# A change to a kernel

A Trainium2 kernel in Tile for eight cores. Each change is traced through the code before it is run; then its result is given, and at the end why.

## The reference

~~~python
import numpy as np
import jax
import jax.numpy as jnp
def _softmax(x, axis=-1):
    return jax.nn.softmax(x, axis=axis)
def _gelu(x):
    return jax.nn.gelu(x, approximate=True)
def _silu(x):
    return jax.nn.silu(x)
def _sigmoid(x):
    return jax.nn.sigmoid(x)
def _layernorm(x, axis=-1, eps=1e-05):
    m = jnp.mean(x, axis=axis, keepdims=True)
    v = jnp.var(x, axis=axis, keepdims=True)
    return (x - m) / jnp.sqrt(v + eps)
def _scatter_add(tgt, idx, src, axis=0):
    return tgt.at[idx].add(src)
def _segment_sum(src, seg, n):
    return jax.ops.segment_sum(src, seg, n)
kernel_name = 'mk_prb_d1_jaxref_r8_fe87ec'
def setup_float32(seed: int=0):
    np.random.seed(seed)
    _w = jnp.asarray
    def _L0_attn_setup():
        import jax, jax.numpy as jnp
        import numpy as np
        B, L, D, H, W = (2, 128, 128, 16, 64)
        DH = D // H
        key = jax.random.key(0)
        ks = jax.random.split(key, 7)
        scale = 0.02
        return {'x': jax.random.normal(ks[0], (B, L, D), dtype=jnp.float32), 'Wq': jax.random.normal(ks[1], (D, D), dtype=jnp.float32) * scale, 'Wk': jax.random.normal(ks[2], (D, D), dtype=jnp.float32) * scale, 'Wv': jax.random.normal(ks[3], (D, D), dtype=jnp.float32) * scale, 'Wo': jax.random.normal(ks[4], (D, D), dtype=jnp.float32) * scale, 'last_k_init': jax.random.normal(ks[5], (W - 1, H, DH), dtype=jnp.float32), 'last_v_init': jax.random.normal(ks[6], (W - 1, H, DH), dtype=jnp.float32)}
    _L0_attn_in = _L0_attn_setup()
    def _L0_ffn_setup():
        import jax, jax.numpy as jnp
        import numpy as np
        E = 32
        H = 128
        I = 64
        G = 8
        TKG = 4
        TOPK = 8
        NSH = 2
        SCALE = 2.5
        key = jax.random.key(0)
        ks = jax.random.split(key, 10)
        s = 0.02
        return {'hidden_states': jax.random.normal(ks[0], (2, 128, H), jnp.float32), 'gate_w': jax.random.normal(ks[1], (E, H), jnp.float32) * s, 'gate_bias': jax.random.normal(ks[2], (E,), jnp.float32) * s, 'w_gate': jax.random.normal(ks[3], (E, I, H), jnp.float32) * s, 'w_up': jax.random.normal(ks[4], (E, I, H), jnp.float32) * s, 'w_down': jax.random.normal(ks[5], (E, H, I), jnp.float32) * s, 'sh_gate': jax.random.normal(ks[6], (I * NSH, H), jnp.float32) * s, 'sh_up': jax.random.normal(ks[7], (I * NSH, H), jnp.float32) * s, 'sh_down': jax.random.normal(ks[8], (H, I * NSH), jnp.float32) * s}
    _L0_ffn_in = _L0_ffn_setup()
    _d = {'L0_attn_x': _L0_attn_in['x'], 'L0_attn_Wq': _L0_attn_in['Wq'], 'L0_attn_Wk': _L0_attn_in['Wk'], 'L0_attn_Wv': _L0_attn_in['Wv'], 'L0_attn_Wo': _L0_attn_in['Wo'], 'L0_attn_last_k_init': _L0_attn_in['last_k_init'], 'L0_attn_last_v_init': _L0_attn_in['last_v_init'], 'L0_ffn_gate_w': _L0_ffn_in['gate_w'], 'L0_ffn_gate_bias': _L0_ffn_in['gate_bias'], 'L0_ffn_w_gate': _L0_ffn_in['w_gate'], 'L0_ffn_w_up': _L0_ffn_in['w_up'], 'L0_ffn_w_down': _L0_ffn_in['w_down'], 'L0_ffn_sh_gate': _L0_ffn_in['sh_gate'], 'L0_ffn_sh_up': _L0_ffn_in['sh_up'], 'L0_ffn_sh_down': _L0_ffn_in['sh_down']}
    _x0 = _d['L0_attn_x']
    _d['L0_attn_x'] = jax.random.normal(jax.random.fold_in(jax.random.key(0), 1), (32, 256, 128), dtype=_x0.dtype)
    del _x0
    return _d
def reference_float32(L0_attn_x, L0_attn_Wq, L0_attn_Wk, L0_attn_Wv, L0_attn_Wo, L0_attn_last_k_init, L0_attn_last_v_init, L0_ffn_gate_w, L0_ffn_gate_bias, L0_ffn_w_gate, L0_ffn_w_up, L0_ffn_w_down, L0_ffn_sh_gate, L0_ffn_sh_up, L0_ffn_sh_down):
    def _L0_attn_ref(x, Wq, Wk, Wv, Wo, last_k_init, last_v_init):
        import jax, jax.numpy as jnp
        import numpy as np
        B, L, D, H, W = (2, 128, 128, 16, 64)
        DH = D // H
        b, l, d = x.shape
        w1, h, dh = last_k_init.shape
        w = w1 + 1
        q = (x @ Wq.T).reshape(b, l, h, dh)
        k = (x @ Wk.T).reshape(b, l, h, dh)
        v = (x @ Wv.T).reshape(b, l, h, dh)
        last_k = jnp.broadcast_to(last_k_init[None], (b, w1, h, dh))
        last_v = jnp.broadcast_to(last_v_init[None], (b, w1, h, dh))
        k_pad = jnp.concatenate([last_k, k], axis=1)
        v_pad = jnp.concatenate([last_v, v], axis=1)
        idx = jnp.arange(l)[:, None] + jnp.arange(w)[None, :]
        k_win = k_pad[:, idx]
        v_win = v_pad[:, idx]
        scores = jnp.einsum('blhd,blwhd->blwh', q, k_win) * dh ** (-0.5)
        attn = jax.nn.softmax(scores, axis=2)
        out = jnp.einsum('blwh,blwhd->blhd', attn, v_win).reshape(b, l, d)
        return out @ Wo.T
    def _L0_ffn_ref(hidden_states, gate_w, gate_bias, w_gate, w_up, w_down, sh_gate, sh_up, sh_down):
        import jax, jax.numpy as jnp
        import numpy as np
        E = 32
        H = 128
        I = 64
        G = 8
        TKG = 4
        TOPK = 8
        NSH = 2
        SCALE = 2.5
        B, S, Hd = hidden_states.shape
        h = hidden_states.reshape(-1, Hd)
        logits = h.astype(jnp.float32) @ gate_w.T
        scores = jax.nn.sigmoid(logits)
        sc = scores + gate_bias
        grp = sc.reshape(-1, G, E // G)
        group_scores = jax.lax.top_k(grp, 2)[0].sum(-1)
        gidx = jax.lax.top_k(group_scores, TKG)[1]
        gmask = jnp.sum(jax.nn.one_hot(gidx, G, dtype=sc.dtype), axis=1)
        smask = jnp.repeat(gmask, E // G, axis=1)
        masked = jnp.where(smask > 0, sc, jnp.zeros_like(sc))
        tki = jax.lax.top_k(masked, TOPK)[1]
        tkw = jnp.take_along_axis(scores, tki, axis=1)
        tkw = tkw / (tkw.sum(-1, keepdims=True) + 1e-20)
        tkw = tkw * SCALE
        combine = (jax.nn.one_hot(tki, E, dtype=tkw.dtype) * tkw[..., None]).sum(1)
        g = jax.nn.silu(jnp.einsum('th,eih->tei', h, w_gate))
        u = jnp.einsum('th,eih->tei', h, w_up)
        routed = jnp.einsum('tei,ehi->th', g * u * combine[:, :, None], w_down)
        sg = jax.nn.silu(h @ sh_gate.T)
        shared = sg * (h @ sh_up.T) @ sh_down.T
        return (routed + shared).reshape(B, S, Hd)
    x = L0_attn_x
    xn = _layernorm(x, axis=-1)
    x = x + _L0_attn_ref(xn, L0_attn_Wq, L0_attn_Wk, L0_attn_Wv, L0_attn_Wo, L0_attn_last_k_init, L0_attn_last_v_init) + _L0_ffn_ref(xn, L0_ffn_gate_w, L0_ffn_gate_bias, L0_ffn_w_gate, L0_ffn_w_up, L0_ffn_w_down, L0_ffn_sh_gate, L0_ffn_sh_up, L0_ffn_sh_down)
    return x
_drawn_inputs = setup_float32
def setup_float32(seed=0):
    import zlib
    import numpy as np
    out = dict(_drawn_inputs(seed))
    spreads = {}
    factors = {'L0_attn_Wq': 8.0,
     'L0_attn_Wk': 8.0,
     'L0_attn_Wv': 8.0,
     'L0_attn_Wo': 4.646,
     'L0_attn_last_k_init': 8.0,
     'L0_attn_last_v_init': 5.649,
     'L0_ffn_gate_w': 8.0,
     'L0_ffn_gate_bias': 8.0,
     'L0_ffn_w_gate': 8.0,
     'L0_ffn_w_up': 8.0,
     'L0_ffn_w_down': 8.0,
     'L0_ffn_sh_gate': 8.0,
     'L0_ffn_sh_up': 8.0,
     'L0_ffn_sh_down': 8.0}
    for name, (base, spread) in spreads.items():
        noise = np.random.default_rng([zlib.crc32(name.encode()), seed]).standard_normal(out[name].shape)
        drawn = base * np.exp(spread * noise) if base else spread * noise
        out[name] = jnp.asarray(drawn.astype(out[name].dtype))
    for name, factor in factors.items():
        out[name] = (out[name] * factor).astype(out[name].dtype)
    return out
def setup_inputs():
    return {k: jnp.asarray(v).astype(jnp.bfloat16) for k, v in setup_float32(0).items()}
def reference(**inputs):
    out = reference_float32(**{k: v.astype(jnp.float32) for k, v in inputs.items()})
    return jax.tree.map(lambda v: v.astype(jnp.bfloat16), out)
~~~

## The kernel

This version passes the check below.

~~~python
import concourse.bass as bass
import concourse.tile as tile
from concourse import mybir
BF = mybir.dt.bfloat16
F32 = mybir.dt.float32
ALU = mybir.AluOpType
ACTF = mybir.ActivationFunctionType
AX = mybir.AxisListType
def input_shard_spec():
    return {"L0_attn_x": (("core_a", "core_b", "hbm"), None, None)}
def kernel(tc, ins, outs):
    nc = tc.nc
    x = ins["L0_attn_x"]
    out = outs[0]
    with tc.sbuf_pool(name="const", bufs=1) as cp, tc.sbuf_pool(name="big", bufs=1) as bp, \
            tc.sbuf_pool(name="work", bufs=1) as wk, tc.psum_pool(name="ps", bufs=1) as pp:
        def bank(tag, bufs, name=None, dt=F32):
            return pp.tile([128, 512 if dt == F32 else 1024], dt, name=name or tag, tag=tag, bufs=bufs)
        G = lambda dt=F32: bank("g", 4, dt=dt)
        x_sb = bp.tile([128, 4, 2, 128], BF, name="x_sb")
        xv = x.rearrange("s (p two) d -> p s two d", two=2)
        w4 = bp.tile([128, 4, 128], BF, name="w4")
        gw = cp.tile([32, 128], BF, name="gw")
        wgT = bp.tile([128, 2176], BF, name="wgT")
        wuT = bp.tile([128, 2176], BF, name="wuT")
        wdT = bp.tile([128, 2176], BF, name="wdT")
        wd = bp.tile([128, 2176], BF, name="wd")
        kini = cp.tile([64, 128], BF, name="kini")
        vini = cp.tile([64, 128], BF, name="vini")
        nc.vector.memset(kini[:], 0.0)
        nc.vector.memset(vini[:], 0.0)
        gb = cp.tile([128, 32], BF, name="gb")
        nc.sync.dma_start(out=x_sb[:, 0:2], in_=xv[:, 0:2])
        nc.scalar.dma_start(out=x_sb[:, 2:4], in_=xv[:, 2:4])
        for i, nme in enumerate(("L0_attn_Wq", "L0_attn_Wk")):
            nc.sync.dma_start(out=w4[:, i], in_=ins[nme][:, :])
        nc.sync.dma_start(out=gw[:], in_=ins["L0_ffn_gate_w"][:, :])
        nc.sync.dma_start_transpose(out=wgT[:, 0:2048], in_=ins["L0_ffn_w_gate"].rearrange("e i h -> (e i) h"))
        nc.sync.dma_start(out=kini[1:64, :], in_=ins["L0_attn_last_k_init"].rearrange("w h d -> w (h d)"))
        for i, nme in ((2, "L0_attn_Wv"), (3, "L0_attn_Wo")):
            nc.sync.dma_start(out=w4[:, i], in_=ins[nme][:, :])
        nc.sync.dma_start(out=vini[1:64, :], in_=ins["L0_attn_last_v_init"].rearrange("w h d -> w (h d)"))
        nc.sync.dma_start(out=gb[:], in_=ins["L0_ffn_gate_bias"][:].partition_broadcast(128))
        nc.sync.dma_start_transpose(out=wgT[:, 2048:2176], in_=ins["L0_ffn_sh_gate"][:, :])
        nc.sync.dma_start_transpose(out=wuT[:, 0:2048], in_=ins["L0_ffn_w_up"].rearrange("e i h -> (e i) h"))
        nc.sync.dma_start_transpose(out=wuT[:, 2048:2176], in_=ins["L0_ffn_sh_up"][:, :])
        nc.sync.dma_start(out=wd[:, 0:2048].rearrange("h (e i) -> h e i", e=32), in_=ins["L0_ffn_w_down"].rearrange("e h i -> h e i"))
        nc.sync.dma_start(out=wd[:, 2048:2176], in_=ins["L0_ffn_sh_down"][:, :])
        def wchunk(w, k):
            return w[:, k:2048:16] if k < 16 else w[:, 2048:2176]
        def dchunk(k):
            return wd[:, k:2048:16] if k < 16 else wd[:, 2048:2176]
        pe_order = tc.manual_schedule(engines={mybir.EngineType.PE, mybir.EngineType.DVE, mybir.EngineType.Pool, mybir.EngineType.Activation})
        pe_order.__enter__()
        ones = cp.tile([128, 128], F32, name="ones")
        nc.gpsimd.memset(ones[:], 1.0)
        identf = cp.tile([128, 128], F32, name="identf")
        nc.gpsimd.affine_select(out=identf[:], in_=ones[:], pattern=[[-1, 128]], compare_op=ALU.is_equal, fill=0.0, base=0, channel_multiplier=1)
        mhalf = cp.tile([128, 8], F32, name="mhalf")
        nc.gpsimd.memset(mhalf[:], -0.5)
        ident = cp.tile([128, 128], BF, name="ident")
        nc.vector.tensor_copy(ident[:], identf[:])
        hm = cp.tile([128, 4], F32, name="hm")
        nc.vector.tensor_reduce(out=hm[:], in_=identf[:].rearrange("p (j h d) -> p h j d", j=4, h=4), axis=AX.XY, op=ALU.add)
        nc.vector.tensor_scalar_mul(hm[:], hm[:], 8.0 ** -0.5)
        rep4 = cp.tile([32, 32, 4], BF, name="rep4")
        nc.vector.tensor_copy(rep4[:], ident[0:32, 0:32].unsqueeze(2).to_broadcast([32, 32, 4]))
        bd16 = cp.tile([128, 16], BF, name="bd16")
        with nc.allow_low_precision("exact 0/1 sums"):
            nc.vector.tensor_reduce(out=bd16[:], in_=identf[:].rearrange("p (g d) -> p g d", d=8), axis=AX.X, op=ALU.add)
        nbd16 = cp.tile([128, 16], BF, name="nbd16")
        nc.vector.tensor_scalar_mul(nbd16[:], bd16[:], -1.0)
        isel = cp.tile([128, 32], BF, name="isel")
        with nc.allow_low_precision("exact 0/1 sums"):
            nc.vector.tensor_reduce(out=isel[:], in_=identf[:].rearrange("p (g i) -> p i g", i=32), axis=AX.X, op=ALU.add)
        rsel = cp.tile([128, 2, 4, 32], BF, name="rsel")
        nc.gpsimd.tensor_copy(rsel[:], ident[:, 0:64].rearrange("p (a i) -> p a i", a=2).unsqueeze(2).to_broadcast([128, 2, 4, 32]))
        warm = cp.tile([1, 8], F32, name="warm")
        nc.gpsimd.memset(warm[:], 0.0)
        nc.scalar.activation(out=warm[:], in_=warm[:], func=ACTF.Silu)
        zer = cp.tile([128, 128], F32, name="zer")
        nc.gpsimd.memset(zer[:], 0.0)
        am0 = cp.tile([128, 128], F32, name="am0")
        amask = cp.tile([128, 128], BF, name="amask")
        for hf in range(2):
            ps = slice(64 * hf, 64 * hf + 64)
            nc.gpsimd.affine_select(out=am0[ps], in_=zer[ps], pattern=[[1, 128]], compare_op=ALU.is_ge, fill=-1e30, base=-1, channel_multiplier=-1)
            nc.gpsimd.affine_select(out=amask[ps], in_=am0[ps], pattern=[[-1, 128]], compare_op=ALU.is_ge, fill=-1e30, base=64, channel_multiplier=1)
        one_r = cp.tile([1, 128], BF, name="one_r")
        xT = bp.tile([128, 4, 128, 2], BF, name="xT")
        xTl = bp.tile([128, 4, 128, 2], BF, name="xTl")
        xTf = xT[:].rearrange("h s p two -> h (s p two)")
        kT = bp.tile([128, 4, 320], BF, name="kT")
        qT = bp.tile([128, 1024], BF, name="qT")
        qbd = bp.tile([128, 4, 1024], BF, name="qbd")
        V4 = bp.tile([128, 16, 544], BF, name="V4")
        V4d = V4[:].rearrange("p b (h x) -> p b h x", x=136)[:, :, :, 0:128].rearrange("p b h (j y) -> p b h j y", y=32)[:, :, :, :, 0:8]
        OT = bp.tile([128, 4, 128, 2], BF, name="OT")
        wT4 = bp.tile([128, 4, 128], BF, name="wT4")
        gwT = cp.tile([128, 32], BF, name="gwT")
        cbc = bp.tile([128, 1024], BF, name="cbc")
        negm = bp.tile([128, 2, 2, 128], BF, name="negm")
        nmx = bp.tile([128, 4, 4, 4, 64], BF, name="nmx")
        oneb = cp.tile([128, 128], BF, name="oneb")
        nc.vector.memset(negm[:].bitcast(F32), 0.0)
        def wtrans(dst, chunk, k0, k1, copy, t):
            for k in range(k0, k1):
                nc.tensor.transpose(t[:, 128 * (k - k0):128 * (k - k0) + 128], chunk(k), ident[:])
            copy(dst[:, 128 * k0:128 * k1], t[:, 0:128 * (k1 - k0)])
        act_copy = lambda o, i: nc.scalar.copy(out=o, in_=i)
        dve_copy = lambda o, i: nc.vector.tensor_copy(o, i)
        def warm_pe(n):
            t = bank("acc", 1)
            for _ in range(n):
                nc.tensor.matmul(t[:], ident[:], ident[:].unsqueeze(1).to_broadcast([128, 4, 128]), start=True, stop=True)
        for q in range(3):
            nc.scalar.activation(out=V4[:, 4 * q:4 * q + 4].rearrange("p a b -> p (a b)").bitcast(F32), in_=zer[:, 0:1].to_broadcast([128, 1088]), func=ACTF.Copy)
        st = wk.tile([128, 8, 6], F32, name="st")
        mv = wk.tile([128, 8, 2], F32, name="mv")
        xn8 = x_sb[:].rearrange("p s two d -> p (s two) d")
        xf = wk.tile([128, 8, 128], F32, name="xf")
        rstd = wk.tile([128, 8], F32, name="rstd")
        nbias = wk.tile([128, 8], F32, name="nbias")
        for half in range(2):
            sl = slice(4 * half, 4 * half + 4)
            for n in range(4 * half, 4 * half + 4):
                nc.vector.bn_stats(out=st[:, n], in_=xn8[:, n])
            for n in range(4 * half, 4 * half + 4):
                nc.vector.bn_aggr(out=mv[:, n], in_=st[:, n])
            nc.vector.tensor_scalar_add(mv[:, sl, 1], mv[:, sl, 1], 1e-5)
            with tc.high_priority():
                nc.gpsimd.tensor_tensor(out=rstd[:, sl], in0=mv[:, sl, 1], in1=mhalf[:, 0:4], op=ALU.pow)
        warm_pe(7)
        tp = bank("u", 2, dt=BF)
        for i in range(2):
            nc.tensor.transpose(tp[:, 128 * i:128 * i + 128], w4[:, i], ident[:])
        nc.tensor.transpose(tp[:, 512:544], gw[:], ident[0:32, 0:32])
        def wvo():
            t = bank("u", 2, dt=BF)
            for i in range(2):
                nc.tensor.transpose(t[:, 128 * i:128 * i + 128], w4[:, 2 + i], ident[:])
            nc.scalar.copy(out=wT4[:, 2:4].rearrange("p a b -> p (a b)"), in_=t[:, 0:256])
            yield
        warm_pe(5)
        xpss = []
        for half in range(2):
            sl = slice(4 * half, 4 * half + 4)
            xps = G()
            xpss.append(xps)
            with tc.high_priority():
                nc.vector.scalar_tensor_tensor(out=nbias[:, sl], in0=mv[:, sl, 0], scalar=-1.0, in1=rstd[:, sl], op0=ALU.mult, op1=ALU.mult)
                for n in (0, 1, 2, 3):
                    n += 4 * half
                    if half or n % 2:
                        nc.vector.tensor_scalar(out=xf[:, n], in0=xn8[:, n], scalar1=rstd[:, n:n + 1], scalar2=nbias[:, n:n + 1], op0=ALU.mult, op1=ALU.add)
                    else:
                        nc.scalar.activation(out=xf[:, n], in_=xn8[:, n], func=ACTF.Identity, scale=rstd[:, n:n + 1], bias=nbias[:, n:n + 1])
                    nc.tensor.transpose(xps[:, 128 * (n % 4):128 * (n % 4) + 128], xf[:, n], identf[:])
                src = xps[:].rearrange("h (s two p) -> h s p two", s=2, two=2)
                nc.scalar.copy(out=xT[:, 2 * half:2 * half + 2], in_=src)
            if half == 0:
                nc.vector.tensor_copy(wT4[:, 0:2].rearrange("p a b -> p (a b)"), tp[:, 0:256])
                nc.vector.tensor_copy(gwT[:], tp[:, 512:544])
        nc.gpsimd.memset(V4[:, 12:16].bitcast(F32), 0.0)
        osel = cp.tile([128, 4, 4, 32], BF, name="osel")
        nc.gpsimd.affine_select(out=osel[:], in_=ones[:, 0:32].unsqueeze(1).unsqueeze(1).to_broadcast([128, 4, 4, 32]), pattern=[[-8, 4], [-1, 4], [1, 32]], compare_op=ALU.is_equal, fill=0.0, base=0, channel_multiplier=0)
        irow = cp.tile([128, 16, 8], BF, name="irow")
        nc.gpsimd.memset(irow[:], 0.0)
        nc.gpsimd.memset(irow[:, :, 4:8], 1.0)
        icol = cp.tile([128, 64], BF, name="icol")
        nc.gpsimd.memset(icol[:], 0.0)
        nc.gpsimd.memset(icol[0:1, :], 1.0)
        nc.gpsimd.memset(oneb[:], 1.0)
        nc.gpsimd.memset(one_r[:], 1.0)
        nc.gpsimd.tensor_copy(V4d[0:64, 0:16:4], vini[:].rearrange("p (j h d) -> p h j d", j=4, h=4).unsqueeze(1).to_broadcast([64, 4, 4, 4, 8]))
        esel = cp.tile([128, 4, 16, 8], BF, name="esel")
        m8 = cp.tile([128, 8], F32, name="m8")
        hse = cp.tile([128, 4, 64], BF, name="hse")
        nc.gpsimd.tensor_copy(hse[:], isel[:, 0:4].unsqueeze(2).to_broadcast([128, 4, 64]))
        hse = hse[:].rearrange("p h q -> p (h q)")
        band = cp.tile([128, 2, 128], BF, name="band")
        def low():
            for half in range(2):
                src = xpss[half][:].rearrange("h (s two p) -> h s p two", s=2, two=2)
                nc.vector.tensor_tensor(out=xTl[:, 2 * half:2 * half + 2], in0=src, in1=xT[:, 2 * half:2 * half + 2], op=ALU.subtract)
                yield
            nc.vector.tensor_reduce(out=m8[:], in_=identf[:].rearrange("p (g d) -> p d g", d=8), axis=AX.X, op=ALU.add)
        lo = low()
        def qk(i, half):
            cs = slice(512 * half, 512 * half + 512)
            mm = bank("u", 2) if half else G()
            nc.tensor.matmul(mm[:], wT4[:, i], xTf[:, cs], start=True, stop=True)
            if i == 0:
                nc.vector.tensor_copy(qT[:, cs], mm[:])
            else:
                nc.scalar.copy(out=kT[:, 2 * half:2 * half + 2, 64:320], in_=mm[:].rearrange("p (s t) -> p s t", s=2))
        sls = {}
        def gate(c, k):
            g_ps = G()
            nc.tensor.matmul(g_ps[:], wchunk(wgT, k), xTf[:, 512 * c:512 * c + 512], start=True, stop=True)
            sl = wk.tile([128, 512], BF, name="sl", bufs=34)
            nc.scalar.activation(out=sl[:], in_=g_ps[:], func=ACTF.Silu)
            sls[c, k] = sl
        next(lo)
        qk(0, 0)
        qk(1, 0)
        qk(0, 1)
        qk(1, 1)
        tk = bank("u", 2, dt=BF)
        nc.tensor.transpose(tk[:, 0:64], kini[:], ident[0:64, 0:64])
        nc.scalar.copy(out=kT[:, :, 0:64], in_=tk[:, 0:64].unsqueeze(1).to_broadcast([128, 4, 64]))
        sq = wk.tile([128, 3, 1024], BF, name="sq")
        def qblock(h0, h1):
            for h in range(h0, h1):
                nc.vector.tensor_scalar_mul(qbd[:, h, :], qT[:], hm[:, h:h + 1])
        qblock(0, 4)
        next(lo)
        nc.vector.tensor_tensor(out=sq[:, 0], in0=qT[:], in1=qT[:], op=ALU.mult)
        nc.vector.tensor_tensor(out=sq[:, 1].rearrange("p (s t) -> p s t", s=4), in0=kT[:, :, 64:320], in1=kT[:, :, 64:320], op=ALU.mult)
        nc.gpsimd.tensor_tensor(out=sq[:, 2].rearrange("p (s t) -> p s t", s=4), in0=kT[:, :, 64:320], in1=qT[:].rearrange("p (s t) -> p s t", s=4), op=ALU.mult)
        sg = wk.tile([128, 8, 32], F32, name="sg")
        def logits():
            lg = bank("u", 2)
            for n in range(8):
                s, two = n // 2, n % 2
                nc.tensor.matmul(lg[:, 32 * n:32 * n + 32], xT[:, s, :, two], gwT[:], start=True, stop=False)
                nc.tensor.matmul(lg[:, 32 * n:32 * n + 32], xTl[:, s, :, two], gwT[:], start=False, stop=True)
            nc.scalar.activation(out=sg[:].rearrange("p n e -> p (n e)"), in_=lg[:, 0:256], func=ACTF.Tanh, scale=0.5)
            yield
        def route1():
            nc.gpsimd.tensor_scalar(out=sg[:], in0=sg[:], scalar1=0.5, scalar2=0.5, op0=ALU.mult, op1=ALU.add)
            sc = wk.tile([128, 8, 32], F32, name="sc")
            nc.gpsimd.tensor_tensor(out=sc[:], in0=sg[:], in1=gb[:].unsqueeze(1).to_broadcast([128, 8, 32]), op=ALU.add)
            s5 = sc[:].rearrange("p n (g a b) -> p (n g) a b", g=8, a=2)
            pmx = wk.tile([128, 64, 2], F32, name="pmx")
            psm = wk.tile([128, 64, 2], F32, name="psm")
            nc.vector.tensor_tensor(out=pmx[:], in0=s5[:, :, :, 0], in1=s5[:, :, :, 1], op=ALU.max)
            nc.gpsimd.tensor_tensor(out=psm[:], in0=s5[:, :, :, 0], in1=s5[:, :, :, 1], op=ALU.add)
            gs = wk.tile([128, 64], F32, name="gs")
            gs2 = wk.tile([128, 64], F32, name="gs2")
            nc.gpsimd.tensor_tensor(out=gs[:], in0=pmx[:, :, 0], in1=pmx[:, :, 1], op=ALU.add)
            nc.vector.tensor_tensor(out=gs2[:], in0=psm[:, :, 0], in1=psm[:, :, 1], op=ALU.max)
            nc.vector.tensor_tensor(out=gs[:], in0=gs[:], in1=gs2[:], op=ALU.max)
            yield
            g8 = wk.tile([128, 8, 8], F32, name="g8")
            gr = wk.tile([128, 8, 8], F32, name="gr")
            for n in range(8):
                nc.vector.max(out=g8[:, n], in_=gs[:, 8 * n:8 * n + 8])
            nc.vector.memset(g8[:, :, 4:8], 3e38)
            for n in range(8):
                nc.vector.match_replace(out=gr[:, n], in_to_replace=g8[:, n], in_values=gs[:, 8 * n:8 * n + 8], imm_value=-3e38)
            yield
            gm = wk.tile([128, 64], F32, name="gm")
            nc.vector.tensor_scalar(out=gm[:], in0=gr[:].rearrange("p a b -> p (a b)"), scalar1=-3e38, scalar2=None, op0=ALU.is_equal)
            mk = wk.tile([128, 8, 32], F32, name="mk")
            nc.vector.tensor_tensor(out=mk[:].rearrange("p n (g a) -> p (n g) a", a=4), in0=sc[:].rearrange("p n (g a) -> p (n g) a", a=4), in1=gm[:].unsqueeze(2).to_broadcast([128, 64, 4]), op=ALU.mult)
            t8 = wk.tile([128, 8, 8], F32, name="t8")
            mr = wk.tile([128, 8, 32], F32, name="mr")
            for n in range(8):
                nc.vector.max(out=t8[:, n], in_=mk[:, n])
            yield
            for n in range(8):
                nc.vector.match_replace(out=mr[:, n], in_to_replace=t8[:, n], in_values=mk[:, n], imm_value=-3e38)
            yield
            wv = wk.tile([128, 8, 32], F32, name="wv")
            nc.vector.scalar_tensor_tensor(out=wv[:], in0=mr[:], scalar=-3e38, in1=sg[:], op0=ALU.is_equal, op1=ALU.mult)
            ws = wk.tile([128, 8], F32, name="ws")
            nc.vector.tensor_reduce(out=ws[:], in_=wv[:], axis=AX.X, op=ALU.add)
            nc.vector.tensor_scalar(out=ws[:], in0=ws[:], scalar1=1e-20, scalar2=0.4, op0=ALU.add, op1=ALU.mult)
            nc.vector.reciprocal(ws[:], ws[:])
            cb = wk.tile([128, 8, 32, 4], BF, name="cb")
            for half in range(2):
                hs = slice(4 * half, 4 * half + 4)
                nc.gpsimd.tensor_tensor(out=cb[:, hs], in0=wv[:, hs].unsqueeze(3).to_broadcast([128, 4, 32, 4]), in1=ws[:, hs].unsqueeze(2).unsqueeze(3).to_broadcast([128, 4, 32, 4]), op=ALU.mult)
            route.append(cb)
            yield
        route = []
        def route2():
            cb = route[0]
            for half in range(2):
                tpc = bank("acc", 1, dt=BF)
                for n in range(4):
                    nc.tensor.transpose(tpc[:, 128 * n:128 * n + 128], cb[:, 4 * half + n].rearrange("p e a -> p (e a)"), ident[:])
                nc.scalar.copy(out=cbc[:, 512 * half:512 * half + 512].rearrange("e (s p two) -> e s p two", s=2, two=2), in_=tpc[:, 0:512].rearrange("e (s two p) -> e s p two", s=2, two=2))
                yield
        bad = wk.tile([1, 1], mybir.dt.int32, name="bad")
        def shift():
            bn = bank("u", 2)
            for i in range(3):
                for n in range(8):
                    nc.tensor.matmul(bn[:, 128 * i + 16 * n:128 * i + 16 * n + 16], sq[:, i, 128 * n:128 * n + 128], (nbd16 if i == 2 else bd16)[:], start=True, stop=True)
            nm = wk.tile([128, 3, 16], BF, name="nm")
            nc.vector.tensor_reduce(out=nm[:], in_=bn[:, 0:384].rearrange("p (i n g) -> p i g n", i=3, n=8), axis=AX.X, op=ALU.max)
            yield
            t = bank("u", 2, dt=BF)
            for i in range(3):
                nc.tensor.transpose(t[0:16, 128 * i:128 * i + 128], nm[:, i], ident[:])
            hx = wk.tile([16, 3], BF, name="hx")
            nc.vector.tensor_reduce(out=hx[:], in_=t[0:16, 0:384].rearrange("p (i n) -> p i n", i=3), axis=AX.X, op=ALU.max)
            nc.vector.tensor_tensor(out=hx[:, 0:1], in0=hx[:, 0:1], in1=hx[:, 1:2], op=ALU.mult)
            yield
            t2 = bank("u", 2, dt=BF)
            for i in range(2):
                nc.tensor.transpose(t2[0:1, 16 * i:16 * i + 16], hx[:, 2 * i:2 * i + 1], ident[0:16, 0:16])
            b1 = wk.tile([1, 2], F32, name="b1")
            nc.vector.tensor_reduce(out=b1[:], in_=t2[0:1, 0:32].rearrange("p (i n) -> p i n", i=2), axis=AX.X, op=ALU.max)
            nb = wk.tile([1, 1], F32, name="nb")
            nc.vector.tensor_scalar(out=nb[:], in0=b1[:, 0:1], scalar1=-1.05 / 1440.0, scalar2=21.0, op0=ALU.mult, op1=ALU.add)
            nbb = wk.tile([1, 1], BF, name="nbb")
            nc.vector.tensor_scalar(out=nbb[:], in0=nb[:], scalar1=0.0, scalar2=200.0, op0=ALU.min, op1=ALU.add)
            nc.vector.scalar_tensor_tensor(out=nb[:], in0=b1[:, 1:2], scalar=8.0 ** -0.5, in1=nbb[:], op0=ALU.mult, op1=ALU.subtract)
            nc.vector.tensor_scalar(out=bad[:], in0=nb[:], scalar1=-1e9, scalar2=None, op0=ALU.is_gt)
            yield
            t3 = bank("u", 2)
            nc.tensor.matmul(t3[:, 0:1], one_r[:], nbb[:], start=True, stop=True)
            ncol = wk.tile([128, 1], F32, name="ncol")
            nc.vector.tensor_copy(ncol[:], t3[:, 0:1])
            for b in range(1, 4):
                nc.vector.tensor_scalar(out=nmx[:, b].rearrange("p s h q -> p s (h q)"), in0=hse.unsqueeze(1).to_broadcast([128, 4, 256]), scalar1=ncol[:, 0:1], scalar2=None, op0=ALU.mult)
            mb = bank("u", 2)
            for a in range(2):
                nc.tensor.matmul(mb[:, 128 * a:128 * a + 128], rsel[:, a].rearrange("p g i -> p (g i)"), amask[:], start=True, stop=True)
            nc.vector.tensor_copy(band[:], mb[:, 0:256].rearrange("p (a r) -> p a r", a=2))
            yield
        def maxpath(b, sp, spare=False):
            if isinstance(b, int):
                qs = lambda js, h, s: qbd[js, h, 256 * s + 64 * b:256 * s + 64 * b + 64]
                ks = lambda js, s: kT[js, s, 64 * b:64 * b + 128]
            else:
                qc = wk.tile([128, 4, 2, 64], BF, name="qc")
                kc = wk.tile([128, 2, 128], BF, name="kc")
                for hf in range(2):
                    nc.vector.tensor_copy(qc[:, :, hf], qbd[:, :, bass.ds(64 * b + 256 * (2 * sp + hf), 64)])
                    nc.vector.tensor_copy(kc[:, hf], kT[:, 2 * sp + hf, bass.ds(64 * b, 128)])
                qs = lambda js, h, s: qc[js, h, s % 2]
                ks = lambda js, s: kc[js, s % 2]
            for jp in range(2):
                ms = {}
                for j in (2 * jp, 2 * jp + 1):
                    ms[j] = bank("u", 2) if j < 2 or not spare else bank(("acc", "o")[j - 2], 1)
                    nc.tensor.matmul(ms[j][:], ident[:], amask[:].unsqueeze(1).to_broadcast([128, 4, 128]), start=True, stop=False, skip_group_check=True)
                for h in range(4):
                    for hf in range(2):
                        for j in ms:
                            js = slice(32 * j, 32 * j + 32)
                            s = 2 * sp + hf
                            nc.tensor.matmul(ms[j][64 * hf:64 * hf + 64, 128 * h:128 * h + 128], qs(js, h, s), ks(js, s), start=False, stop=True, skip_group_check=True)
                for j in ms:
                    nc.vector.tensor_reduce(out=negm[:, 0 if isinstance(b, int) else 1, sp, 32 * j:32 * j + 4], in_=ms[j][:].rearrange("p (h r) -> p h r", h=4), axis=AX.X, op=ALU.max, negate=True)
                yield
            t = bank("u", 2, dt=BF)
            nc.tensor.transpose(t[:, 0:128], negm[:, 0 if isinstance(b, int) else 1, sp], ident[:])
            for hf in range(2):
                nc.vector.tensor_tensor(out=nmx[:, b, 2 * sp + hf] if isinstance(b, int) else nmx[:, bass.ds(b, 1), 2 * sp + hf].rearrange("p o h q -> p (o h) q"), in0=t[:, 64 * hf:64 * hf + 64].unsqueeze(1).to_broadcast([128, 4, 64]), in1=isel[:, 0:4].unsqueeze(2).to_broadcast([128, 4, 64]), op=ALU.mult)
            yield
        def vseq(s):
            mm = bank("u", 2)
            for b in range(4):
                lo = 256 * s + 64 * (b - 1)
                if b == 0:
                    nc.tensor.matmul(mm[64:128, 0:128], xTf[:, 256 * s:256 * s + 64], wT4[:, 2], start=True, stop=True)
                else:
                    nc.tensor.matmul(mm[:, 128 * b:128 * b + 128], xTf[:, lo:lo + 128], wT4[:, 2], start=True, stop=True)
            m4 = mm[:].rearrange("p (b j h d) -> p b h j d", b=4, j=4, h=4)
            nc.scalar.copy(out=V4d[64:128, 4 * s], in_=m4[64:128, 0])
            nc.scalar.copy(out=V4d[:, 4 * s + 1:4 * s + 4], in_=m4[:, 1:4])
            yield
        def wtrans_g(tag, *a):
            wtrans(*a, bank(tag, 1, dt=BF))
            yield
        o_of = {}
        def scores(s, pair):
            sps = [G() for j in range(4)]
            for a in range(2):
                for j in range(4):
                    r = slice(32 * j, 32 * j + 32)
                    o = sps[j][:].rearrange("p (g a q) -> p g a q", a=2, q=32)[:, :, a]
                    nc.tensor.matmul(o, band[r, a], isel[r].unsqueeze(1).to_broadcast([32, 8, 32]), start=a == 0, stop=False, skip_group_check=True)
            for j in range(4):
                r = slice(32 * j, 32 * j + 32)
                st_ = pair[1] - pair[0]
                nc.tensor.matmul(sps[j][:].rearrange("p (i f) -> p i f", i=2), oneb[r], nmx[r, pair[0]:pair[1] + 1:st_, s].rearrange("p i h q -> p i (h q)"), start=False, stop=False, skip_group_check=True)
            for i, b in enumerate(pair):
                c0 = 256 * s + 64 * b
                for j in range(4):
                    r = slice(32 * j, 32 * j + 32)
                    nc.tensor.matmul(sps[j][:, 256 * i:256 * i + 256], kT[r, s, 64 * b:64 * b + 128], qbd[r, :, c0:c0 + 64], start=False, stop=True, skip_group_check=True)
            pts = []
            for j in range(4):
                pt = wk.tile([128, 2, 4, 64], BF, name="pt", bufs=18)
                nc.scalar.activation(out=pt[:].rearrange("p a b c -> p (a b c)"), in_=sps[j][:], func=ACTF.Exp)
                pts.append(pt)
            return pts
        def weighted(s, pair, pts):
            if s not in o_of:
                o_of[s] = bank("o", 1)
                nc.tensor.matmul(o_of[s][:, 256:320], irow[:].rearrange("p a b -> p (a b)"), icol[:], start=True, stop=False, skip_group_check=True)
            o_ps = o_of[s]
            for i, b in enumerate(pair):
                blk = 4 * s + b
                for h in range(4):
                    for j in range(4):
                        nc.tensor.matmul(o_ps[32 * j:32 * j + 32, 64 * b:64 * b + 64], V4[:, blk, 128 * h + 32 * j:128 * h + 32 * j + 32], pts[j][:, i, h], start=False, stop=True, skip_group_check=True)
                for h in range(4):
                    for j in range(4):
                        nc.tensor.matmul(o_ps[32 * j:32 * j + 32, 256:320], osel[:, h, b], pts[j][:, i, h], start=False, stop=True, skip_group_check=True)
        def norm1(s):
            o_ps = o_of[s]
            osb = wk.tile([128, 256], F32, name="osb", bufs=2)
            nc.vector.tensor_copy(osb[:], o_ps[:, 0:256])
            rd = wk.tile([128, 64], BF, name="rd", bufs=2)
            with nc.allow_low_precision("softmax weights are bf16"):
                nc.vector.reciprocal(rd[:], o_ps[:, 256:320])
            return osb, rd
        def norm2(s, osb, rd):
            rb = bank("u", 2)
            for b in range(4):
                nc.tensor.matmul(rb[:, 64 * b:64 * b + 64], esel[:, b].rearrange("p g d -> p (g d)"), rd[:], start=True, stop=True)
            nc.vector.tensor_tensor(out=OT[:, s].rearrange("p a b -> p (a b)"), in0=osb[:], in1=rb[:, 0:256], op=ALU.mult)
        acc = {}
        ups = [(c, k) for c in range(2) for k in range(17)]
        pend = []
        raw = []
        routed = []
        def up(c, k):
            cs = slice(512 * c, 512 * c + 512)
            u_ps = bank("u", 2)
            nc.tensor.matmul(u_ps[:], wchunk(wuT, k), xTf[:, cs], start=True, stop=True)
            a = wk.tile([128, 512], BF, name="a", bufs=18)
            nc.vector.tensor_tensor(out=a[:], in0=sls[c, k][:], in1=u_ps[:], op=ALU.mult)
            pend.append((c, k, a))
            raw.append((c, k, a))
            if routed:
                combine()
        def combine():
            while raw:
                c, k, a = raw.pop(0)
                if k < 16:
                    ins_e = (nc.vector if k % 4 == 3 else nc.gpsimd).tensor_tensor(out=a[:], in0=a[:], in1=cbc[:, 512 * c:512 * c + 512], op=ALU.mult)
                    if (c, k) == (0, 0):
                        tc.hold_ready_signals([list(range(8))], ins_e.ins)
        def down(c, k, a):
            if k == 0:
                acc[c] = bank("acc", 1)
                nc.tensor.matmul(acc[c][:], ident[:], x_sb[:, 2 * c:2 * c + 2].rearrange("p s two d -> p (s two d)"), start=True, stop=False, skip_group_check=True)
            av = a[:].rearrange("p (s q two) -> p s q two", s=2, two=2)
            for n in range(4):
                nc.tensor.matmul(acc[c][:, 128 * n:128 * n + 128], av[:, n // 2, :, n % 2], wdT[:, 128 * k:128 * k + 128], start=False, stop=False, skip_group_check=True)
        def ffn(limit, lag=5):
            if len(pend) >= lag:
                down(*pend.pop(0))
            if len(ups) > limit:
                up(*ups.pop(0))
        res = bp.tile([128, 8, 128], BF, name="res")
        parts = [(0, 2), (2, 3), (3, 4)]
        buf = [bp.tile([128, 8, 256 * (b - a)], BF, name="buf%d" % a) for a, b in parts]
        def finish(c, seqs):
            while pend and pend[0][0] == c:
                down(*pend.pop(0))
            for s in seqs:
                for two in range(2):
                    n = 2 * (s - 2 * c) + two
                    nc.tensor.matmul(acc[c][:, 128 * n:128 * n + 128], OT[:, s, :, two], wT4[:, 3], start=False, stop=True, skip_group_check=True)
            n0, n1 = 2 * seqs[0], 2 * seqs[-1] + 2
            nc.scalar.copy(out=res[:, n0:n1].rearrange("p n d -> p (n d)"), in_=acc[c][:, 128 * n0 - 512 * c:128 * n1 - 512 * c])
        def chain(*gens):
            for g in gens:
                yield from g
        def step(g):
            if g is not None:
                next(g, None)
        wd_t = [wtrans_g(("acc", "o", "acc")[g], wdT, dchunk, 8 * g, min(17, 8 * g + 8), act_copy) for g in range(3)]
        U = lambda: up(*ups.pop(0))
        D = lambda: down(*pend.pop(0))
        A, B = (1, 2), (0, 3)
        sh, m0, m1, rt = shift(), maxpath(0, 0, True), maxpath(0, 1), route2()
        r1 = route1()
        def g1(n=1):
            gate(0, len(sls))
            warm_pe(n)
        def S(*gs):
            for g in gs:
                step(g)
        def UD(n, c=1, lag=4):
            for _ in range(n):
                if ups and ups[0][0] <= c:
                    U()
                if routed and len(pend) >= lag:
                    D()
        def unsafe():
            flag = nc.values_load(bad[:], min_val=0, max_val=1, skip_runtime_bounds_check_because="a comparison writes 0 or 1")
            with tc.If(flag != 0, preferred_fallthrough_block=True):
                with tc.For_i(1, 4) as b:
                    for sp in range(2):
                        for _ in maxpath(b, sp):
                            pass
        def gs(n, w=0):
            for _ in range(n):
                if len(sls) < 17:
                    gate(0, len(sls))
            if w:
                warm_pe(w)
        gs(3)
        S(wvo(), m0, m0)
        gs(3)
        S(sh)
        gs(2)
        S(sh, wd_t[0])
        gs(2)
        S(sh, m0, wd_t[1])
        gs(2)
        S(logits())
        gs(1)
        S(sh, lo)
        unsafe()
        S(vseq(0), r1)
        gs(1)
        S(vseq(1), r1)
        gs(1)
        S(wd_t[2])
        gs(17)
        S(r1)
        for b in range(4):
            nc.gpsimd.tensor_scalar(out=esel[:, b], in0=bd16[:].unsqueeze(2).to_broadcast([128, 16, 8]), scalar1=m8[:, b:b + 1], scalar2=None, op0=ALU.mult)
        assert len(sls) == 17, len(sls)
        def N1(s):
            nrm[s] = norm1(s)
        nrm = {}
        def attend(s0, s1, c, n, extra=()):
            extra = iter(extra)
            def E():
                for f in next(extra, ()):
                    f()
            a0 = scores(s0, A)
            E()
            UD(n[0], c)
            b0 = scores(s0, B)
            E()
            UD(1, c)
            weighted(s0, A, a0)
            E()
            UD(n[1], c)
            a1 = scores(s1, A)
            E()
            UD(1, c)
            weighted(s0, B, b0)
            E()
            UD(2, c)
            N1(s0)
            UD(n[2], c)
            b1 = scores(s1, B)
            E()
            norm2(s0, *nrm[s0])
            UD(2, c)
            weighted(s1, A, a1)
            UD(n[3], c)
            return b1
        r = lambda: step(r1)
        q = lambda: step(rt)
        b1 = attend(0, 1, 0, (3, 2, 1, 2), ((r,), (r,), (), (), (q, q, lambda: routed.append(1))))
        acts = [[lambda: UD(1, 0)], [lambda: UD(1, 0)], [lambda: weighted(1, B, b1)], [lambda: UD(1, 0)], [lambda: N1(1), lambda: UD(1, 0)], [lambda: UD(1, 0)], [lambda: norm2(1, *nrm[1])]]
        todo = [vseq(2), vseq(3), m1, m1, m1]
        for k in range(17):
            gate(1, k)
            for f in acts.pop(0) if acts else ():
                f()
            if not acts:
                UD(1, 0, 1)
                if todo and k % 2:
                    step(todo.pop(0))
        while pend:
            D()
        finish(0, (0, 1))
        while todo:
            step(todo.pop(0))
        b3 = attend(2, 3, 1, (4, 3, 2, 2))
        while ups:
            UD(1)
        while pend:
            D()
        weighted(3, B, b3)
        N1(3)
        finish(1, (2,))
        norm2(3, *nrm[3])
        finish(1, (3,))
        pe_order.__exit__(None, None, None)
        with tc.collective(replica_groups=[list(range(8))], shared_outs=[t[:] for t in buf], sems=3) as cc:
            ov = out.rearrange("(r s) (p two) d -> p r s two d", s=4, two=2)
            for i, (a, b) in enumerate(parts):
                cc.remote_dma_broadcast_einops(buf[i][:], res[:, 2 * a:2 * b].rearrange("p n d -> p (n d)"), remote_sem=cc.sems[i], repeat="R p f -> S p R f")
            for i, (a, b) in enumerate(parts):
                cc.wait_inc(cc.sems[i], 16, acquire=[buf[i][:]])
                for r in range(8):
                    nc.sync.dma_start(out=ov[:, r, a:b], in_=buf[i][:, r].rearrange("p (s two d) -> p s two d", s=b - a, two=2))
~~~

## The check

Each version is built for the chip and then run in the instruction-level simulator with its race detector on. The run must end, and the outputs must be finite and agree with the reference within bounds. A version can fail by a data race, a semaphore race, a deadlock, NaN or inf, wrong values, a read of memory that it has not written, or a refusal by the build. The simulator fills memory that was never written with NaN and refuses most reads of bytes that still belong to an earlier tile. Tile gives a tile its slot at its first write; tiles of one tag take their slots in the order in which the code first writes them, while other ready work may be reordered; a deadlock over slots is found when the kernel is built.

## Change 1, to the kernel above

~~~diff
--- before.py
+++ after.py
@@ -307,9 +307,9 @@
             nb = wk.tile([1, 1], F32, name="nb")
             nc.vector.tensor_scalar(out=nb[:], in0=b1[:, 0:1], scalar1=-1.05 / 1440.0, scalar2=21.0, op0=ALU.mult, op1=ALU.add)
             nbb = wk.tile([1, 1], BF, name="nbb")
-            nc.vector.tensor_scalar(out=nbb[:], in0=nb[:], scalar1=0.0, scalar2=200.0, op0=ALU.min, op1=ALU.add)
+            nc.vector.tensor_scalar_min(nbb[:], nb[:], 0.0)
             nc.vector.scalar_tensor_tensor(out=nb[:], in0=b1[:, 1:2], scalar=8.0 ** -0.5, in1=nbb[:], op0=ALU.mult, op1=ALU.subtract)
-            nc.vector.tensor_scalar(out=bad[:], in0=nb[:], scalar1=-1e9, scalar2=None, op0=ALU.is_gt)
+            nc.vector.tensor_scalar(out=bad[:], in0=nb[:], scalar1=75.0, scalar2=None, op0=ALU.is_gt)
             yield
             t3 = bank("u", 2)
             nc.tensor.matmul(t3[:, 0:1], one_r[:], nbb[:], start=True, stop=True)
@@ -322,7 +322,7 @@
                 nc.tensor.matmul(mb[:, 128 * a:128 * a + 128], rsel[:, a].rearrange("p g i -> p (g i)"), amask[:], start=True, stop=True)
             nc.vector.tensor_copy(band[:], mb[:, 0:256].rearrange("p (a r) -> p a r", a=2))
             yield
-        def maxpath(b, sp, spare=False):
+        def maxpath(b, sp, tags="uuuu", per=2):
             if isinstance(b, int):
                 qs = lambda js, h, s: qbd[js, h, 256 * s + 64 * b:256 * s + 64 * b + 64]
                 ks = lambda js, s: kT[js, s, 64 * b:64 * b + 128]
@@ -334,10 +334,10 @@
                     nc.vector.tensor_copy(kc[:, hf], kT[:, 2 * sp + hf, bass.ds(64 * b, 128)])
                 qs = lambda js, h, s: qc[js, h, s % 2]
                 ks = lambda js, s: kc[js, s % 2]
-            for jp in range(2):
+            for jp in range(4 // per):
                 ms = {}
-                for j in (2 * jp, 2 * jp + 1):
-                    ms[j] = bank("u", 2) if j < 2 or not spare else bank(("acc", "o")[j - 2], 1)
+                for j in range(per * jp, per * jp + per):
+                    ms[j] = bank({"u": "u", "a": "acc", "o": "o"}[tags[j]], 2 if tags[j] == "u" else 1)
                     nc.tensor.matmul(ms[j][:], ident[:], amask[:].unsqueeze(1).to_broadcast([128, 4, 128]), start=True, stop=False, skip_group_check=True)
                 for h in range(4):
                     for hf in range(2):
@@ -354,7 +354,7 @@
                 nc.vector.tensor_tensor(out=nmx[:, b, 2 * sp + hf] if isinstance(b, int) else nmx[:, bass.ds(b, 1), 2 * sp + hf].rearrange("p o h q -> p (o h) q"), in0=t[:, 64 * hf:64 * hf + 64].unsqueeze(1).to_broadcast([128, 4, 64]), in1=isel[:, 0:4].unsqueeze(2).to_broadcast([128, 4, 64]), op=ALU.mult)
             yield
         def vseq(s):
-            mm = bank("u", 2)
+            mm = bank("o", 1)
             for b in range(4):
                 lo = 256 * s + 64 * (b - 1)
                 if b == 0:
@@ -426,7 +426,7 @@
             cs = slice(512 * c, 512 * c + 512)
             u_ps = bank("u", 2)
             nc.tensor.matmul(u_ps[:], wchunk(wuT, k), xTf[:, cs], start=True, stop=True)
-            a = wk.tile([128, 512], BF, name="a", bufs=18)
+            a = wk.tile([128, 512], BF, name="a", bufs=26)
             nc.vector.tensor_tensor(out=a[:], in0=sls[c, k][:], in1=u_ps[:], op=ALU.mult)
             pend.append((c, k, a))
             raw.append((c, k, a))
@@ -436,7 +436,7 @@
             while raw:
                 c, k, a = raw.pop(0)
                 if k < 16:
-                    ins_e = (nc.vector if k % 4 == 3 else nc.gpsimd).tensor_tensor(out=a[:], in0=a[:], in1=cbc[:, 512 * c:512 * c + 512], op=ALU.mult)
+                    ins_e = (nc.vector if k % 2 else nc.gpsimd).tensor_tensor(out=a[:], in0=a[:], in1=cbc[:, 512 * c:512 * c + 512], op=ALU.mult)
                     if (c, k) == (0, 0):
                         tc.hold_ready_signals([list(range(8))], ins_e.ins)
         def down(c, k, a):
@@ -473,7 +473,7 @@
         U = lambda: up(*ups.pop(0))
         D = lambda: down(*pend.pop(0))
         A, B = (1, 2), (0, 3)
-        sh, m0, m1, rt = shift(), maxpath(0, 0, True), maxpath(0, 1), route2()
+        sh, m0, m1, rt = shift(), maxpath(0, 0, "uuao"), maxpath(0, 1, "oooo", 1), route2()
         r1 = route1()
         def g1(n=1):
             gate(0, len(sls))
@@ -481,11 +481,12 @@
         def S(*gs):
             for g in gs:
                 step(g)
+        done = [0]
         def UD(n, c=1, lag=4):
             for _ in range(n):
                 if ups and ups[0][0] <= c:
                     U()
-                if routed and len(pend) >= lag:
+                if routed and len(pend) >= lag and pend[0][0] <= done[0]:
                     D()
         def unsafe():
             flag = nc.values_load(bad[:], min_val=0, max_val=1, skip_runtime_bounds_check_because="a comparison writes 0 or 1")
@@ -496,10 +497,13 @@
                             pass
         def gs(n, w=0):
             for _ in range(n):
-                if len(sls) < 17:
-                    gate(0, len(sls))
+                if len(sls) < 34:
+                    gate(len(sls) // 17, len(sls) % 17)
             if w:
                 warm_pe(w)
+        def es():
+            for b in range(4):
+                nc.gpsimd.tensor_scalar(out=esel[:, b], in0=bd16[:].unsqueeze(2).to_broadcast([128, 16, 8]), scalar1=m8[:, b:b + 1], scalar2=None, op0=ALU.mult)
         gs(3)
         S(wvo(), m0, m0)
         gs(3)
@@ -517,12 +521,17 @@
         gs(1)
         S(vseq(1), r1)
         gs(1)
-        S(wd_t[2])
-        gs(17)
-        S(r1)
-        for b in range(4):
-            nc.gpsimd.tensor_scalar(out=esel[:, b], in0=bd16[:].unsqueeze(2).to_broadcast([128, 16, 8]), scalar1=m8[:, b:b + 1], scalar2=None, op0=ALU.mult)
-        assert len(sls) == 17, len(sls)
+        es()
+        r = lambda: step(r1)
+        q = lambda: step(rt)
+        w2 = lambda: step(wd_t[2])
+        u = lambda: UD(1)
+        m = lambda: step(m1)
+        for fs in ((r,), (w2, u), (r,), (u,), (r,), (u,), (lambda: step(vseq(2)),), (u,), (lambda: step(vseq(3)),), (u,), (q, u), (q, u, lambda: routed.append(1)), (u,), (m,), (u,), (m,), (u,), (m,), (u,), (m,), (u,), (m,)):
+            gs(1)
+            for f in fs:
+                f()
+        gs(34)
         def N1(s):
             nrm[s] = norm1(s)
         nrm = {}
@@ -555,25 +564,16 @@
             weighted(s1, A, a1)
             UD(n[3], c)
             return b1
-        r = lambda: step(r1)
-        q = lambda: step(rt)
-        b1 = attend(0, 1, 0, (3, 2, 1, 2), ((r,), (r,), (), (), (q, q, lambda: routed.append(1))))
-        acts = [[lambda: UD(1, 0)], [lambda: UD(1, 0)], [lambda: weighted(1, B, b1)], [lambda: UD(1, 0)], [lambda: N1(1), lambda: UD(1, 0)], [lambda: UD(1, 0)], [lambda: norm2(1, *nrm[1])]]
-        todo = [vseq(2), vseq(3), m1, m1, m1]
-        for k in range(17):
-            gate(1, k)
-            for f in acts.pop(0) if acts else ():
-                f()
-            if not acts:
-                UD(1, 0, 1)
-                if todo and k % 2:
-                    step(todo.pop(0))
-        while pend:
+        b1 = attend(0, 1, 1, (2, 2, 1, 2))
+        weighted(1, B, b1)
+        N1(1)
+        UD(2)
+        norm2(1, *nrm[1])
+        while pend[0][0] == 0:
             D()
         finish(0, (0, 1))
-        while todo:
-            step(todo.pop(0))
-        b3 = attend(2, 3, 1, (4, 3, 2, 2))
+        done[0] = 1
+        b3 = attend(2, 3, 1, (3, 3, 2, 2))
         while ups:
             UD(1)
         while pend:
~~~

### Trace

1. The hunks in order.
 - `shift`: `nbb` becomes `min(nb, 0)` with no +200; the threshold for `bad` goes from -1e9 to 75.
 - `maxpath`: `spare` becomes `tags`/`per`; PSUM tags u, acc, o.
 - `vseq`: its bank moves from "u" (2) to "o" (1).
 - `a`: bufs 18 to 26.
 - `combine`: odd `k` goes to the vector engine instead of `k % 4 == 3`.
 - `m0` uses "uuao"; `m1` uses "oooo", `per=1`.
 - `UD` gains the test `pend[0][0] <= done[0]`; `gs` counts to 34; `es` holds the `esel` writes.
 - The middle schedule is replaced by a 22-entry list; both `attend` calls and their surroundings change.

2. Does the unshifted `nbb` break the softmax in blocks 1 to 3? `b1[0]` is the largest product, per head, of |q|² and |k|² over new keys. The initial keys are absent from `sq[:, 1]`, but a query at position 64 or later has a 64-key window that begins at `kT` index 65 or beyond, so only block 0 sees them, and block 0 gets exact maxima from `m0` and `m1`. Weights of 0.16 over 128 unit inputs give q and k a deviation near 1.8, so |q|² averages 26 and peaks near 100. The product is about 1e4, and `nb = 21 - 1.05e4/1440` is about 13.7, so `nbb` is 0. Scores are bounded by sqrt(1e4/8), about 35; exp(35) is 1.6e15, finite in bf16 and fp32.
 If the product grew, the tangent bound sqrt(B/8) <= B/1440 + 45 keeps the shifted score under about 66, still below exp overflow.

3. What does `bad` become? `nb` holds the largest negated self score minus `nbb`, at most about 35, below 75, so the flag is 0 and the `If` is skipped. Who then writes `nmx[:, 1:4]`? `shift` does, in its loop `for b in range(1, 4)`, for all four sequences, before `unsafe()`. A denominator contains the self term, at least exp(-75) = 2.7e-33, whose reciprocal fits bf16. The old +200 depended on the branch always rewriting these rows; that dependence goes together with the forced flag. Closed.

4. `maxpath` trips. `m0`: `per=2`, jp 0 takes u, u; jp 1 takes acc, o; two yields and one after the transpose, met by `S(wvo(), m0, m0)` and `S(sh, m0, wd_t[1])`. `m1`: four trips of one "o" bank each, plus the transpose part, so five steps; the list holds `m` at entries 14, 16, 18, 20, 22: five. `nmx[:, 0, 2:4]` is complete before `attend(0, 1)`. Inside the loop the default "uuuu" with `per=2` uses two u banks, as declared.
 Could one bank of `m1` take writes from two row tiles at once? The mask matmul spans all rows, and the following ones use only rows `32*j`; the next j takes a new tile that waits for the reduce to release the slot. The Trainium skill's PSUM page warns of different row tiles in one bank; here the full-height matmul shares rows with each later one, and the engine page says matmuls start and complete in program order.

5. Tag "o", one slot, in order: `m0` j=3, `wd_t[1]`, vseq 0, vseq 1, vseq 2 (entry 7), vseq 3 (entry 9), four of `m1`, `o_of[0]`, `o_of[1]`, `o_of[2]`, `o_of[3]`. Every occupant's last reader is written before the next occupant's first matmul. `N1(0)` precedes `weighted(1, A, a1)`; `N1(1)` precedes `attend(2, 3)`; `N1(2)` precedes `weighted(3, A, ..)`. No cycle. The banks declared are g 4, u 2, acc 1, o 1: eight.

6. Tag "acc", one slot, from the 22-entry list on: `wd_t[2]` at entry 2, `route2` at 11 and 12, `acc[0]` from the first `D`, then `acc[1]`. Can a down with c=1 demand `acc[1]` before `finish(0)` reads `acc[0]`? `UD` refuses while `done[0]` is 0, and `done[0] = 1` stands after `finish(0, (0, 1))`. No warm-up matmul follows, since the `gs` calls pass w=0. Closed.

7. Gate counts. `gs` before the list: 3+3+2+2+2+1+1+1 = 15. Entry 1 makes gate 15, entry 2 gate 16, entry 3 (1, 0), entry 19 the 34th; later `gs` calls do nothing. `sl` has 34 slots. The first `u` uses `sls[0, 0]`, long present.
 `route1` has five yields: two steps beside vseq 0 and 1, three at entries 1, 3, 5, so `route.append(cb)` precedes `q` at 11. Both halves of `cbc` are written by entry 12, before `routed` is set.

8. `a` and `pend`. Ups at entries 2, 4, 6, 8, 10, 11, 12 make seven without combine. Entry 13: the eighth up combines all eight, then one down, leaving 7. Entries 15, 17, 19, 21 each add one and drain one: 12 ups, 5 downs.
 `attend(0, 1, 1, ..)` runs 13 `UD`: the first twelve drain `(0, 5)` to `(0, 16)`, the thirteenth meets c=1 and only adds: 25 ups, 17 downs, pend 8. `UD(2)` gives 10. `while pend[0][0] == 0` finds a nonempty list with c=1 at its head and ends; no index error. `attend(2, 3)` has 16 `UD`: 7 ups bring the total to 34, peak 11, then drains to 3, and the final loop empties it. Eleven is under 26. Could a down read an uncombined tile? Once `routed` is set every `up` empties `raw` before any `D`.

9. Space: `a` grows 8 KiB. The pools add up to roughly 8.4 KB const, 87.6 KB big and 104.3 KB work, about 200 KB per partition against the 208 KiB (213 KB) that the skill's SBUF page gives as usable. About 12 KB remains.

10. New operands. `tensor_scalar_min` on a [1, 1] SBUF tile is ordinary vector work. Odd-`k` combines are SBUF bf16 with both inputs starting at partition 0, so the skill's quadrant hang does not arise. (0, 0) stays on Pool for `hold_ready_signals`. `es()` reads `m8`, written by the third step of `lo` in `S(sh, lo)`, and `esel` is read only in `norm2`. vseq 2 and 3 write `V4d` after the Pool memset of blocks 12 to 15, tracked by Tile.

11. Weighing: the riskiest new access is the single "o" slot shared by vseq, `m1` and the attention accumulators; the program order in step 5, with each reader ahead of the next writer, closes it. The numeric change closes by steps 2 and 3. The forecast is a pass.

Verdict before the run: it passes the check (chance of passing: 86 in 100).

### Result

The version passed the check.

## Why change 1 passed

A near version produced NaN or inf:

~~~text
concourse.bass_interp.WorkerFailure: Worker process crashed during simulation: 1 (exit code 1), 2 (exit code 1), 3 (exit code 1), 4 (exit code 1), 5 (exit code 1), 6 (exit code 1), 7 (exit code 1), 8 (exit code 1)
Worker 1 raised bass_rust.NonfiniteError: dt.float32@g_718_set:[[512, 128], [1, 512]]_acted has 32768 nonfinite elements, 50%
(The other workers' errors are in this exception's `raised`, and on stderr.)
~~~

From that version to this one (the hunks that bear on the fault; 10 others are left out):

~~~diff
--- before.py
+++ after.py
@@ -308,7 +308,7 @@
             nc.vector.tensor_scalar(out=nb[:], in0=b1[:, 0:1], scalar1=-1.05 / 1440.0, scalar2=21.0, op0=ALU.mult, op1=ALU.add)
             nbb = wk.tile([1, 1], BF, name="nbb")
-            nc.vector.tensor_scalar(out=nbb[:], in0=nb[:], scalar1=0.0, scalar2=200.0, op0=ALU.min, op1=ALU.add)
+            nc.vector.tensor_scalar_min(nbb[:], nb[:], 0.0)
             nc.vector.scalar_tensor_tensor(out=nb[:], in0=b1[:, 1:2], scalar=8.0 ** -0.5, in1=nbb[:], op0=ALU.mult, op1=ALU.subtract)
-            nc.vector.tensor_scalar(out=bad[:], in0=nb[:], scalar1=1e9, scalar2=None, op0=ALU.is_gt)
+            nc.vector.tensor_scalar(out=bad[:], in0=nb[:], scalar1=75.0, scalar2=None, op0=ALU.is_gt)
             yield
             t3 = bank("u", 2)
~~~

The likeliest place for a break is the softmax shift of blocks 1 to 3. `shift()` writes those rows of `nmx` from `ncol`, a copy of `nbb`, and `scores` adds them before `Exp`. The parent's `nbb` carried +200, harmless only because `bad` compared with -1e9, so the `If` always ran and `maxpath` overwrote the rows.

The near version keeps `scalar2=200.0` but compares with `1e9`: the flag is 0, the branch is skipped, and +200 stays. exp overflows fp32 above about 88.7. The message fits: 32768 of 65536 elements is 50%, and the band leaves 64 of 128 keys unmasked per query. Pair `A`, blocks 1 and 2, has every unmasked score overflow and every masked one give 0; pair `B`, with its exact block 0, would give at most 25%. So this is likely the first `scores(s0, A)`.

Here `tensor_scalar_min(nbb[:], nb[:], 0.0)` drops the offset, and the threshold 75 sends any self term below exp(-75) to the exact path. By sqrt(B/8) <= B/1440 + 45 the shifted score stays under about 66. The rule is arithmetic from the code.

The single "o" and "acc" slots hold through write order and `pend[0][0] <= done[0]`.

On a chip. No chip run of this version is shown, and a pass in the simulator leaves that open.

The trace in hindsight. Steps 2 and 3 decided it: the +200 and the forced flag leave together, and the remaining shift keeps exp finite. The recounts agree: 15 gates before the list and the 34th at entry 19; 12 ups and 5 downs after the list; 13 and 16 `UD` iterations in the two `attend` calls; a peak of 11 tiles; about 200 KB in all. The pass settles the slot order, the space and the finite result for these inputs. The |q|² peak near 100 and the score near 35 in steps 2 and 3 are estimates, and whether the `If` is skipped is not shown by the result; either path is sound.

To carry over. When a change turns an always-taken fallback into a conditional one, check that the values it used to overwrite are usable by themselves: here the shift fed to `Exp` and the flag's threshold had to change together.
